# A change to a kernel

A Trainium2 kernel in raw Bass. Each change is traced through the code before it is run; then its result is given, and at the end why.

## The inputs

The reference program's inputs, by name, type and shape:

~~~text
x: float32 [16, 128, 512]
ctx_1024: float32 [16, 2048, 512]
L0_xattn_wq: float32 [512, 512]
L0_xattn_bq: float32 [512]
L0_xattn_wk: float32 [512, 512]
L0_xattn_bk: float32 [512]
L0_xattn_wv: float32 [512, 512]
L0_xattn_bv: float32 [512]
L0_xattn_wo: float32 [512, 512]
L0_xattn_bo: float32 [512]
L0_attn_in_proj_w: float32 [2048, 512]
L0_attn_conv_w: float32 [1024, 4]
L0_attn_conv_b: float32 [1024]
L0_attn_x_proj_w: float32 [64, 1024]
L0_attn_dt_proj_w: float32 [1024, 32]
L0_attn_dt_proj_b: float32 [1024]
L0_attn_A_log: float32 [1024, 16]
L0_attn_D: float32 [1024]
L0_attn_out_proj_w: float32 [512, 1024]
L0_attn_mlp_w1: float32 [2048, 512]
L0_attn_mlp_b1: float32 [2048]
L0_attn_mlp_w2: float32 [512, 2048]
L0_attn_mlp_b2: float32 [512]
L0_attn_norm1_w: float32 [512]
L0_ffn_cond: float32 [4, 2048, 256]
L0_ffn_mask: float32 [4, 2048]
L0_ffn_W_shared: float32 [512, 512]
L0_ffn_W_expert: float32 [512, 512]
L0_ffn_W_gate: float32 [512, 7]
L0_ffn_bias: float32 [512]
~~~

## The kernel

This version passes the check below. Parts that the changes do not touch are left out, as marked.

~~~python
from contextlib import ExitStack
import numpy as np
import concourse.bass as bass
from concourse import mybir
F32 = mybir.dt.float32
F32R = mybir.dt.float32r
ALU = mybir.AluOpType
ACT = mybir.ActivationFunctionType
AX = mybir.AxisListType
P = 128
LN_EPS = 1e-5
RMS_EPS = 1e-6
class Chain:
    def __init__(self, eng, sem):
        self.eng, self.sem, self.base, self.n = eng, sem, 0, 0
# ... lines 16 to 24 left out
def cross_attention(nc, x, wq_t, bq, ctx_t, wk_t, wv_t, bk, bv, bo, q_dram, attn_dram, x_dram, heads, semaphores):
# ... lines 26 to 47 left out
    with ExitStack() as ctx:
        def sb(name, shape, dt=F32):
            return ctx.enter_context(nc.sbuf_tensor(name, shape, dt))
        def sem(name):
            return semaphores.enter_context(nc.semaphore(name))
# ... lines 53 to 118 left out
        def block_cols(s):
            return slice(s * block_keys, (s + 1) * block_keys)
        def head_rows(j):
            return slice(j * hd, (j + 1) * hd)
# ... lines 123 to 186 left out
        def run_gpsimd(pool):
# ... lines 188 to 195 left out
            def low_part(n, slot):
                pool.wait_ge(c_hi_ready, n + 1)
                pool.tensor_tensor(c_lo[:, slot], c_raw[:], c_hi[:, slot].bitcast(F32),
                                   ALU.subtract).then_inc(c_lo_ready, 1)
# ... lines 200 to 222 left out
        def run_scalar(act):
            act.sem_inc(v_ready, chunks)
            def high_queries(i):
                for b in range(group):
                    act.wait_ge(turned, i * group + b + 1)
                    act.copy(xn_hi[i % 2][:, :, b * P:(b + 1) * P],
# ... lines 229 to 244 left out
            def batch(i):
                for s in range(blocks):
# ... lines 247 to 251 left out
                    for r in range(per_block):
# ... lines 253 to 257 left out
                        act.copy(v_sb[:, s * per_block + r, :], value_bank(s, r)).then_inc(v_ready, 1)
                for t in range(tiles):
# ... lines 260 to 266 left out
                    if t == 0:
                        act.wait_ge(proj_ready, (i + 1) * blocks * 2 * chunks)
                        act.copy(v_sb[:, tiles - 1, :], value_bank(blocks - 1, per_block - 1)).then_inc(v_ready, 1)
            with act.Fori(0, batches) as i:
                batch(i)
        def run_vector(dve):
# ... lines 273 to 277 left out
            def split_weights(n, loaded, hi, lo):
                dve.wait_ge(loaded, 16)
                raw = v_sb[:, n * chunks:(n + 1) * chunks, :]
                dve.tensor_copy(hi[:], raw).then_inc(weights_high, 1)
                dve.wait_ge(weights_high, n + 1)
                dve.tensor_tensor(lo[:], raw, hi[:].bitcast(F32), ALU.subtract).then_inc(weights_split, 1)
# ... lines 284 to 286 left out
            def normalise(i):
# ... lines 288 to 299 left out
                for b in range(group):
                    ins = dve.tensor_scalar(xn[:, b, :], x_sb[i][:, b, :], moments[:, b, 0:1],
                                            rstd[:, b:b + 1], ALU.subtract, ALU.mult)
                ins.then_inc(xn_ready, 1)
            def low_queries(i):
                for b in range(group):
                    cols = slice(b * P, (b + 1) * P)
                    dve.wait_ge(xn_hi_ready, i * group + b + 1)
                    dve.tensor_tensor(xn_lo[i % 2][:, :, cols], turned_ps[:, b, :].rearrange("p (k t) -> p k t", t=P),
                                      xn_hi[i % 2][:, :, cols].bitcast(F32), ALU.subtract).then_inc(xn_lo_ready, 1)
# ... lines 310 to 314 left out
            dve.tensor_tensor(wq_lo, wq, wq_hi.bitcast(F32), ALU.subtract).then_inc(wq_split, 1)
# ... lines 316 to 324 left out
            def split_queries(i):
# ... lines 326 to 328 left out
                dve.tensor_tensor(q_lo[:], q_raw[:], q_hi[:].bitcast(F32), ALU.subtract).then_inc(q_split, 1)
            def low_keys(n, s, g):
                dve.wait_ge(k_hi_ready, n * chunks + g + 1)
                dve.scalar_tensor_tensor(k_lo[:, g, block_cols(s)], proj[:, g % 2, :], bk_sb[:, g:g + 1],
                                         k_hi[:, g, block_cols(s)].bitcast(F32), ALU.add, ALU.subtract
# ... lines 334 to 341 left out
            def divide(i, g):
                n = i * chunks + g
                qs = slice(g * queries, (g + 1) * queries)
# ... lines 345 to 401 left out
        def run_tensor(pe):
# ... lines 403 to 413 left out
            def project_queries(i, g):
                if i * chunks + g >= 2:
                    pe.wait_ge(q_ready, i * chunks + g - 1)
                cols = slice(g * P, (g + 1) * P)
# ... lines 418 to 448 left out
            def project_k(i, s, g, first):
# ... lines 450 to 459 left out
                gs = slice(g * P, (g + 1) * P)
# ... lines 461 to 464 left out
            def project_v(i, s, r, part=None):
# ... lines 466 to 474 left out
                rs = slice(r * P, (r + 1) * P)
# ... lines 476 to 495 left out
            def score_tile(i, t):
                ts = slice(t * P, (t + 1) * P)
# ... lines 498 to 582 left out
def mamba(nc, x, attn_dram, wo_t, w_in_t, conv_w, conv_b, w_x_t, w_dt_t, dt_b, a_log, d_skip,
# ... lines 584 to 592 left out
    T = group * seq
    pairs = inner_chunks // 2
    SG = 2
    groups = states // SG
    units = groups * pairs
    rows = rank + 2 * states
    half = inner_chunks // 2
    LAST_PAIR_AT = units - groups
    assert seq == P and inner_chunks == 2 * chunks == 8 and rows == 64 and pairs == 4 and taps == 4
    assert steps % 2 == 0 and rank % 32 == 0
    PE_HEADS, PE_OUT_LAST, PE_TURN, PE_IN_X, PE_X, PE_DT = (0, 2), 3, 6, (8, 9, 10, 12), 16, (18, 21)
    PE_IN_Z, PE_OUT = (13, 14, 15, 17, 22, 23, 25, 26), (27, 29, 31)
    POOL_DT_U1, POOL_DT_H1, POOL_DT_U2, POOL_DT_U3, POOL_RSTD, POOL_OUT = 0, 3, 6, 8, 5, 11
    POOL_LOW = (26, 31)
    POOL_DT_H0 = 30
# ... lines 608 to 614 stand in the diff
    POOL_C, POOL_C_LAST = (10, 11, 12, 17, 19), (9, 12, 26, 28)
    C_BEHIND = 2
    bc_dram = nc.dram_tensor("bc_scratch", (steps, 2 * states, T), F32).ap()
    with ExitStack() as ctx:
        def sb(name, shape, dt=F32):
            return ctx.enter_context(nc.sbuf_tensor(name, shape, dt))
        def psum(name, shape):
            return ctx.enter_context(nc.psum_tensor(name, shape, F32))
        def sem(name):
            return semaphores.enter_context(nc.semaphore(name))
        xn = sb("b_xn", [P, 2, group, width])
        conv_w_sb, conv_b_sb = sb("b_conv_w", [P, inner_chunks, taps]), sb("b_conv_b", [P, inner_chunks])
        a_neg, d_sb = sb("b_a", [P, inner_chunks, states]), sb("b_d", [P, inner_chunks])
        ident = sb("b_ident", [P, P])
        zeros = sb("b_zeros", [P, SG * 2 * group])
# ... lines 630 to 703 left out
        def wait_for_c_product(eng, i, m):
            if m in on_pool(i):
                eng.wait_ge(y_part_pool, i * len(POOL_C) + on_pool(i).index(m) + 1)
# ... lines 707 to 716 left out
        def run_sync(sp, store_last, wait_for_scores, load_first):
# ... lines 718 to 721 left out
            for half_k in range(2):
                wait_for_scores(half_k)
                ks = slice(half_k * chunks // 2, (half_k + 1) * chunks // 2)
                sp.dma_start(wo[:, ks], wo_v[:, ks]).then_inc(wo_loaded, 16)
# ... lines 726 to 796 left out
        def run_gpsimd(pool, in_last_step):
# ... lines 798 to 812 left out
            def norm_rstd(j):
# ... lines 814 to 818 left out
                pool.tensor_tensor(shift_ln[:], zeros[:, 0:group], shift_ln[:], ALU.subtract).then_inc(shift_ready, 1)
# ... lines 820 to 825 left out
            def rounding_error(j, h):
                pool.wait_ge(rounded, j * 2 + h + 1)
                pool.tensor_tensor(e_neg[h], e_neg[h], e_round[h], ALU.subtract).then_inc(low_ready, 1)
# ... lines 829 to 838 left out
            def make_dt_u(j, par, p):
                pool.wait_ge(dt_ready, j * 2 + p // 2 + 1)
                pool.wait_ge(u_ready, j + 1)
                pair = slice(2 * p, 2 * p + 2)
# ... lines 843 to 846 left out
            def body(i, par, first, last):
                j = i + 1
                for m in range(units):
# ... lines 850 to 871 left out
                    if not last:
                        if m == POOL_RSTD:
                            norm_rstd(j)
                        if m in POOL_LOW:
                            rounding_error(j, POOL_LOW.index(m))
# ... lines 877 to 883 left out
        def run_scalar(act, in_last_step, attention_done):
# ... lines 885 to 904 left out
            def take_turned(j):
                for b in range(group):
                    act.wait_ge(turned, j * group + b + 1)
                    act.copy(xn_t[:, :, b * P:(b + 1) * P],
# ... lines 909 to 916 left out
            def silu_u(j, par):
                for h in range(2):
                    act.wait_ge(x_taken, j * pairs + (h + 1) * (pairs // 2))
                    hc = slice(h * half, (h + 1) * half)
                    ins = act.activation(u[:, par, hc, :], u[:, par, hc, :], ACT.Silu)
                ins.then_inc(u_ready, 1)
            def take_z(j, par, n):
                act.wait_ge(z_product, j * pairs + n + 1)
                act.copy(gate[par][:, 2 * n:2 * n + 2, :],
# ... lines 926 to 929 left out
            def take_dbc(j, first):
# ... lines 931 to 933 left out
                act.copy(dt_low[0:rank, :], work[0:rank, 0, 0:T])
                act.copy(bc_rows[rank:rows, :], work[rank:rows, 0, 0:T]).then_inc(dbc_ready, 1)
# ... lines 936 to 944 left out
            def exp_of_abs(j, h):
                act.wait_ge(abs_ready, j * 2 + h + 1)
                act.activation(e_neg[h], e_neg[h], ACT.Exp, scale=-1.0).then_inc(exp_ready, 1)
            def round_sum(j, h):
                act.wait_ge(exp_ready, j * 2 + h + 1)
                act.activation(e_round[h], e_neg[h], ACT.Copy, bias=1.0).then_inc(one_added, 1)
                act.wait_ge(one_added, j * 2 + h + 1)
                act.activation(e_round[h], e_round[h], ACT.Copy, bias=-1.0).then_inc(rounded, 1)
# ... lines 953 to 960 left out
                ins.then_inc(y_begun, 1)
            def front(j, par):
                layernorm(j, par)
                take_turned(j)
                act.wait_ge(x_half_loaded, X_HALF_LOADED)
                for n in range(pairs):
                    tap(j, par, n)
                act.wait_ge(loaded, LOADED)
                act.activation(a_neg[:], a_neg[:], ACT.Exp).then_inc(a_ready, 1)
                silu_u(j, par)
                take_z(j, par, 0)
                take_dbc(j, True)
                take_t(j, par, 0)
                exp_of_abs(j, 0)
# ... lines 975 to 982 stand in the diff
                for m in range(units):
                    p, g = m // groups, m % groups
                    if m in Y_BEGIN:
                        if first and m == Y_BEGIN[0]:
                            attention_done(act)
                        begin_sums(i, par, p)
                    if not first or m >= 2:
                        k, n = (i, m - 2) if m >= 2 else (i - 1, units + m - 2)
                        if n in on_pool(k):
                            act.wait_ge(scanned, k * units + n + 1)
                        else:
                            wait_for_c_product(act, k, n)
                    if m % (units // 2) == 0:
                        act.wait_ge(dt_ready, i * 2 + p // 2 + 1)
                    slot = decay[:, m % 2].rearrange("p (q t) -> p q t", t=seq)
                    act.copy(slot[:, :, 0], zeros[:])
                    for s in range(SG):
                        for cc in range(2):
                            c, q = 2 * p + cc, (s * 2 + cc) * group
# ... lines 1002 to 1008 stand in the diff
                    if first:
                        if m in ACT_FIRST_Z:
                            take_z(i, par, 1 + ACT_FIRST_Z.index(m))
                    else:
                        if m == ACT_SQUARES:
                            take_squares(i - 1)
                        if m == ACT_SCALE:
                            scale_out(i - 1)
                    if last:
                        in_last_step(m)
                        continue
                    if m == ACT_XN:
                        layernorm(j, 1 - par)
                    if m == ACT_XN_T:
                        take_turned(j)
                    if m in ACT_TAP:
                        tap(j, 1 - par, ACT_TAP.index(m))
# ... lines 1026 to 1029 left out
                    if m in ACT_ABS:
                        take_t(j, 1 - par, ACT_ABS.index(m))
                    if m in ACT_EXP:
                        exp_of_abs(j, ACT_EXP.index(m))
                    if m in ACT_ROUND:
                        round_sum(j, ACT_ROUND.index(m))
                    if m == ACT_LOG0:
                        log(j, 0)
                    if m in ACT_Z:
                        take_z(j, 1 - par, ACT_Z.index(m))
# ... lines 1040 to 1042 left out
        def run_vector(dve, divide_last):
# ... lines 1044 to 1067 left out
            def rounding_error(j, h):
                dve.wait_ge(rounded, j * 2 + h + 1)
                dve.tensor_tensor(e_neg[h], e_neg[h], e_round[h], ALU.subtract).then_inc(low_ready, 1)
# ... lines 1071 to 1079 left out
            def end_pair(i, par, p):
                dve.wait_ge(summed, i * units + (p + 1) * groups + 4)
                dve.wait_ge(gate_ready, i + 1)
                pair = slice(2 * p, 2 * p + 2)
# ... lines 1084 to 1087 left out
                dve.wait_ge(xn_ready, t + 1)
                if not last:
                    dve.wait_ge(dt_ready, t * 2 + 4)
                for b in range(group):
                    dve.wait_ge(out_ready, t * group + b + 1)
                    dve.tensor_tensor(mix[:, b, :], work[:, b, :], xn[:, par, b, :], ALU.add).then_inc(sum_ready, 1)
            def front(j, par):
                chain.base, chain.n = 0, 0
                for b in range(group):
                    add_heads(j, b, 2 - b)
                divide_last()
                dve.wait_ge(x_half_loaded, X_HALF_LOADED)
                for n in range(pairs):
                    convolve(j, par, n)
                dve.wait_ge(a_ready, 1)
# ... lines 1103 to 1109 stand in the diff
                chain.base, chain.n = (i + 1) * FRONT_LINKS, 0
                for m in range(units):
                    p, g = m // groups, m % groups
                    dve.wait_ge(decay_ready, i * units + m + 1)
                    dve.wait_ge(drive_ready, i * units + m + 1)
                    increments = drive[:, m % 4].rearrange("p n c t -> p (n c t)")
                    state = increments if m in on_pool(i) else decay[:, m % 2]
                    dve.tensor_tensor_scan(state, decay[:, m % 2], increments,
                                           0.0, ALU.mult, ALU.add).then_inc(scanned, 1)
                    if g == 0:
                        if p > 0:
                            end_pair(i, par, p - 1)
                        elif not first:
                            end_pair(i - 1, 1 - par, pairs - 1)
                    if m not in on_pool(i):
                        dve.wait_ge(scanned, i * units + m + 1)
                        if p == 0:
                            dve.wait_ge(bc_loaded[g], i * 32 + 32)
                        dve.tensor_tensor(drive[:, m % 4],
                                          decay[:, m % 2].rearrange("p (n c t) -> p n c t", c=2, t=T),
                                          bc[:, g, 1].unsqueeze(2).to_broadcast([P, SG, 2, T]),
# ... lines 1131 to 1136 stand in the diff
                        add_heads(j, DVE_X1.index(m), 2)
                    if m in DVE_CONV:
                        convolve(j, 1 - par, DVE_CONV.index(m))
                if not last:
                    assert chain.n == FRONT_LINKS, chain.n
            run_steps(dve, front, body, lambda: end_pair(steps - 1, 1, pairs - 1))
            return lambda: add_input(steps - 1, 1, True)
        def run_tensor(pe, values_last):
            pe.sem_inc(summed, 4)
            pe.wait_ge(ready, 7)
            pe.wait_ge(wo_loaded, WO_LOADED)
            def project_heads(j, b, first):
                if b == 0:
                    pe.wait_ge(attn_loaded, j * 16 + 16)
                    if not first:
# ... lines 1152 to 1234 left out
            def body(i, par, first, last):
                j = i + 1
                for m in range(units):
# ... lines 1238 to 1247 left out
                    if not last:
                        if m in PE_HEADS:
                            project_heads(j, PE_HEADS.index(m), False)
                        if m == PE_TURN:
                            turn(j, 1 - par)
                        if m in PE_IN_X:
                            project_in_x(j, PE_IN_X.index(m))
                        if m == PE_X:
                            project_x(j, 1 - par)
                        if m in PE_DT:
                            project_dt(j, PE_DT.index(m))
                        if m in PE_IN_Z:
                            project_in_z(j, PE_IN_Z.index(m) // 2, PE_IN_Z.index(m) % 2)
                    if m in PE_OUT:
                        project_out(i, par, PE_OUT.index(m), last)
# ... lines 1263 to 1265 left out
            return lambda: project_out(steps - 1, 1, pairs - 1, True), sum_added
        return run_sync, run_gpsimd, run_scalar, run_vector, run_tensor
def feed_forward(nc, x1_dram, zm_dram, w1_t, b1, w2_t, b2, norm_w, w_gate, w_shared_t, w_expert_t, bias, out, semaphores):
    batches, _, width = x1_dram.shape
    hidden = w2_t.shape[0]
    gates = w_gate.shape[1]
    chunks, hidden_chunks = width // P, hidden // P
    group = 2
    steps = batches // group
    T = group * P
    LOWEST = -3.4e38
    LAG = 3
    GATES_READY = 3
    piece = 2
    pieces = hidden_chunks // piece
# ... lines 1281 to 1286 stand in the diff
        def sb(name, shape, dt=F32):
            return ctx.enter_context(nc.sbuf_tensor(name, shape, dt))
        def psum(name, shape):
            return ctx.enter_context(nc.psum_tensor(name, shape, F32))
        def sem(name):
            return semaphores.enter_context(nc.semaphore(name))
        mix = sb("c_mix", [P, group, width])
        b2_sb, norm_sb, bias_sb = sb("c_b2", [P, width]), sb("c_norm", [P, width]), sb("c_bias", [P, width])
        w_g, w_g_parts = sb("c_w_g", [P, chunks, gates]), sb("c_w_g_parts", [P, chunks, 2, 8], F32R)
        mean_sq = sb("c_mean_sq", [P, group])
        rms_rstd, rstd = sb("c_rms_rstd", [P, group]), sb("c_rstd", [P, group])
        stats, moments = sb("c_stats", [P, group, 6]), sb("c_moments", [P, group, 2])
        top = sb("c_top", [P, group, 8])
        neg_top, exps, exp_sum = sb("c_neg_top", [P, group]), sb("c_exps", [P, group, 8]), sb("c_exp_sum", [P, group])
        two, two_sum, token_weight = sb("c_two", [P, group, 2]), sb("c_two_sum", [P, group]), sb("c_tw", [P, group])
        wait_taker = sb("c_wait_taker", [P, 1])
        w1_hi = sb("c_w1_hi", [P, chunks, hidden], F32R)
        with nc.sbuf_tensor("c_w1_raw", [P, chunks, hidden], F32) as w1_raw:
# ... lines 1305 to 1309 left out
        logits, b1_sb = sb("c_logits", [P, group, 8]), sb("c_b1", [P, hidden_chunks])
        zm = sb("c_zm", [P, 2, group, width])
        zm_hi, zm_lo = sb("c_zm_hi", [P, chunks, T], F32R), sb("c_zm_lo", [P, chunks, T], F32R)
        w2_hi = sb("c_w2_hi", [P, hidden_chunks, width], F32R)
        with nc.sbuf_tensor("c_w2_raw", [P, hidden_chunks, width], F32) as w2_raw:
            pass
        w2_lo = sb("c_w2_lo", [P, hidden_chunks, width], F32R)
        w_s_hi = sb("c_w_s_hi", [P, chunks, width], F32R)
        with nc.sbuf_tensor("c_w_s_raw", [P, chunks, width], F32) as w_s_raw:
            pass
        w_s_lo = sb("c_w_s_lo", [P, chunks, width], F32R)
        w_e_hi = sb("c_w_e_hi", [P, chunks, width], F32R)
        with nc.sbuf_tensor("c_w_e_raw", [P, chunks, width], F32) as w_e_raw:
            pass
        w_e_lo = sb("c_w_e_lo", [P, chunks, width], F32R)
        with nc.sbuf_tensor("c_squares", [P, width], F32) as squares_raw:
            pass
        xf_hi, xf_lo = sb("c_xf_hi", [P, chunks, T], F32R), sb("c_xf_lo", [P, chunks, T], F32R)
        h_hi = sb("c_h_hi", [P, 4, T], F32R)
        with nc.sbuf_tensor("c_h", [P, 4, T], F32) as h:
            pass
        h_lo = sb("c_h_lo", [P, 4, T], F32R)
        xf = sb("c_xf", [P, group, width])
        out_sb = x1 = xf
        squares = squares_raw[:]
        acc = psum("c_acc", [P, group, 512])
        experts_ps = psum("c_experts_ps", [P, 2, 512])
        turned_ps = psum("c_turned_ps", [P, group, 512])
        ring = psum("c_ring", [P, 2, 512])
        ready = sem("c_ready")
        zm_loaded, x1_loaded = sem("c_zm_loaded"), sem("c_x1_loaded")
        w1_loaded = (sem("c_w1_even_loaded"), sem("c_w1_odd_loaded"))
        w2_loaded = (sem("c_w2_even_loaded"), sem("c_w2_odd_loaded"))
# ... lines 1343 to 1348 stand in the diff
        h_used = sem("c_h_used")
        zm_biased = sem("c_zm_biased")
        mix_ready, squared, rms_ready = sem("c_mix_ready"), sem("c_squared"), sem("c_rms")
        x2_ready = sem("c_x2_ready")
        moments_ready, rstd_ready, xf_ready = sem("c_moments_ready"), sem("c_rstd_ready"), sem("c_xf_ready")
        xf_turned, xf_hi_ready, xf_lo_ready = sem("c_xf_turned"), sem("c_xf_hi_ready"), sem("c_xf_lo_ready")
        experts_high, experts_split = sem("c_experts_high"), sem("c_experts_split")
        gate_ready, gate_taken, w_g_split = sem("c_gate_ready"), sem("c_gate_taken"), sem("c_w_g_split")
        logits_ready, exp_ready = sem("c_logits_ready"), sem("c_exp_ready")
        ffn_ready, ffn_taken = sem("c_ffn_ready"), sem("c_ffn_taken")
        out_stored = sem("c_out_stored")
        dve_order = sem("c_dve_order")
        x1_v, zm_v, out_v = (t.rearrange("(s b) t d -> s t b d", b=group) for t in (x1_dram, zm_dram, out))
        def run_steps(eng, body):
            body(0, 0, True, False)
# ... lines 1364 to 1370 left out
        def piece_cols(n):
            return slice(n * piece * P, (n + 1) * piece * P)
        def piece_rows(n):
            return slice(n * piece, (n + 1) * piece)
        def load_w2(sp, n):
            sp.dma_start(w2_raw[:, piece_rows(n), :], w2_v[:, piece_rows(n), :]).then_inc(w2_loaded[n % 2], 16)
        def load_first(sp, wait_for_scan, wait_for_sum):
            for n in range(pieces):
# ... lines 1379 to 1387 left out
        def high_w1(act, m):
            if m in ACT_HIGH:
                n = ACT_HIGH.index(m)
                act.wait_ge(w1_loaded[n % 2], (n // 2 + 1) * 16)
                act.copy(w1_hi[:, :, piece_cols(n)], w1_raw[:, :, piece_cols(n)]).then_inc(w1_high, 1)
        def low_w1(pool, n):
            cols = piece_cols(n)
            pool.wait_ge(w1_high, n + 1)
            pool.tensor_tensor(w1_lo[:, :, cols], w1_raw[:, :, cols], w1_hi[:, :, cols].bitcast(F32),
                               ALU.subtract).then_inc(w1_split, 1)
        def first_low_w1(pool, m):
            if m in POOL_LOW:
                low_w1(pool, POOL_LOW.index(m))
        def run_sync(sp, store_last_zm):
# ... lines 1402 to 1404 left out
            for n in range(2, pieces):
# ... lines 1406 to 1411 left out
            sp.dma_start(w_s_raw[:], w_shared_t.rearrange("(k p) o -> p k o", p=P)).then_inc(experts_loaded, 16)
            sp.dma_start(x1[:], x1_v[0]).then_inc(x1_loaded, 16)
            for dst, src in ((w_g[:], w_gate.rearrange("(k p) o -> p k o", p=P)),
                             (w_e_raw[:], w_expert_t.rearrange("(k p) o -> p k o", p=P))):
                sp.dma_start(dst, src).then_inc(experts_loaded, 16)
# ... lines 1417 to 1427 left out
            for b in range(group):
                sp.wait_ge(ffn_taken, (steps - 1) * group + b + 2)
                sp.dma_start(out_v[steps - 1, :, b], out_sb[:, b]).then_inc(out_stored, 16)
            sp.wait_ge(out_stored, 16 * (steps + group))
        CONSTS_LOADED, EXPERTS_LOADED = 3 * 16, 3 * 16
        def run_gpsimd(pool, weigh_last):
            pool.memset(ident[:], 0.0).then_inc(ready, 1)
            pool.memset(eps_ln[:], LN_EPS).then_inc(ready, 1)
            pool.memset(eps_rms[:], RMS_EPS).then_inc(ready, 1)
            pool.memset(minus_half[:], -0.5).then_inc(ready, 1)
            pool.memset(logits[:], LOWEST).then_inc(ready, 1)
            pool.wait_ge(ready, 5)
            pool.affine_select(out=ident[:], in_=ident[:], compare_op=ALU.not_equal, fill=1.0, base=0,
                               pattern=[[-1, P]], channel_multiplier=1).then_inc(ready, 1)
            for n in range(len(POOL_LOW), pieces):
# ... lines 1443 to 1449 stand in the diff
            low_w2(1)
# ... lines 1451 to 1456 stand in the diff
                        ks = slice(2 * n, 2 * n + 2)
                        pool.wait_ge(experts_high, 2 * e + n + 1)
                        pool.tensor_tensor(lo[:, ks, :], raw[:, ks, :], hi[:, ks, :].bitcast(F32),
                                           ALU.subtract).then_inc(experts_split, 1)
            def make_rstd(n, out, variance, eps, done, at=slice(0, group)):
                pool.tensor_tensor(out[:, at], variance, eps[:, at], ALU.add).then_inc(done, 1)
                pool.wait_ge(done, n * 2 + 1)
                pool.tensor_tensor(out[:, at], out[:, at], minus_half[:, at], ALU.pow).then_inc(done, 1)
            def tail(t):
                ones = [slice(b, b + 1) for b in range(group)]
                for b in range(group):
                    pool.wait_ge(squared, t * group + b + 1)
                    make_rstd(t + b, rms_rstd, mean_sq[:, ones[b]], eps_rms, rms_ready, ones[b])
                for b in range(group):
                    pool.wait_ge(moments_ready, t + b + 1)
                    make_rstd(t + b, rstd, moments[:, ones[b], 1], eps_ln, rstd_ready, ones[b])
            def body(t, par, first, last):
                pool.wait_ge(consts_loaded, CONSTS_LOADED)
                pool.wait_ge(zm_turned, (t + 1) * group)
# ... lines 1476 to 1482 stand in the diff
                pool.wait_ge(squared, (t + 1) * group)
                make_rstd(t, rms_rstd, mean_sq[:], eps_rms, rms_ready)
                pool.wait_ge(moments_ready, t + 1)
                make_rstd(t, rstd, moments[:, :, 1], eps_ln, rstd_ready)
            run_steps(pool, body)
        def run_scalar(act, take_last_squares, scale_last):
            act.sem_inc(h_ready, 2)
            def take_zm(i):
                for b in range(group):
                    act.wait_ge(zm_turned, i * group + b + 1)
                    act.copy(zm_hi[:, :, b * P:(b + 1) * P],
                             turned_ps[:, b, :].rearrange("p (k t) -> p k t", t=P)).then_inc(zm_hi_ready, 1)
            def take_squares(t):
                for b in range(group):
                    act.wait_ge(mix_ready, t * group + b + 1 + group)
                    act.activation(squares, mix[:, b, :], ACT.Square, scale=float(width) ** -0.5,
                                   accum_out=mean_sq[:, b:b + 1]).then_inc(squared, 1)
                    act.wait_ge(squared, t * group + b + 1)
            def take_xf(t):
                for b in range(group):
                    act.wait_ge(xf_turned, t * group + b + 1)
                    cols, turned = slice(b * P, (b + 1) * P), turned_ps[:, b, :].rearrange("p (k t) -> p k t", t=P)
                    act.copy(xf_hi[:, :, cols], turned).then_inc(xf_hi_ready, 1)
            def exponentials(t):
                act.wait_ge(logits_ready, t + 1)
                for b in range(group):
# ... lines 1509 to 1514 stand in the diff
            def body(i, par, first, last):
                for m in range(hidden_chunks):
                    act.wait_ge(h_product, i * hidden_chunks + m + 1)
                    act.wait_ge(h_used, i * hidden_chunks + m + 1)
# ... lines 1519 to 1526 stand in the diff
                    if m == ACT_XF:
                        take_xf(i - 1)
                    if m == ACT_EXP:
                        exponentials(i - 1)
                if not last:
                    take_zm(i + 1)
            def tail(t):
                take_squares(t)
                take_xf(t)
                for b in range(group):
                    act.wait_ge(logits_ready, t + b + 1)
                    act.activation(exps[:, b, :], top[:, b, :], ACT.Exp, bias=neg_top[:, b:b + 1],
                                   accum_out=exp_sum[:, b:b + 1]).then_inc(exp_ready, 1)
            run_steps(act, body)
            tail(steps - 1)
        def run_vector(dve, add_last_input):
            chain = Chain(dve, dve_order)
            dve.sem_inc(h_lo_ready, 4)
            dve.sem_inc(mix_ready, group)
            dve.sem_inc(ffn_taken, 1)
            dve.wait_ge(ready, 6)
            TAIL_LINKS = group + 11
# ... lines 1549 to 1566 stand in the diff
                    dve.wait_ge(zm_hi_ready, i * group + b + 1)
                    dve.tensor_tensor(zm_lo[:, :, cols], turned_ps[:, b, :].rearrange("p (k t) -> p k t", t=P),
                                      zm_hi[:, :, cols].bitcast(F32), ALU.subtract).then_inc(zm_lo_ready, 1)
            def split_h(i, m):
                n = i * hidden_chunks + m
                dve.wait_ge(h_ready, n + 1 + 2)
                dve.wait_ge(h_used, n + 1)
                dve.tensor_copy(h_hi[:, m % 4, :], h[:, m % 4, :]).then_inc(h_hi_ready, 1)
                dve.wait_ge(h_hi_ready, n + 1)
                dve.tensor_tensor(h_lo[:, m % 4, :], h[:, m % 4, :], h_hi[:, m % 4, :].bitcast(F32),
                                  ALU.subtract).then_inc(h_lo_ready, 1)
            def add_mlp(t, par):
                dve.wait_ge(h_used, (t + 1) * hidden_chunks + 4)
                dve.wait_ge(ffn_taken, t * group + 1)
                dve.wait_ge(zm_biased, t + 1)
# ... lines 1582 to 1599 left out
            def make_xf(t):
                dve.wait_ge(rstd_ready, t * 2 + 2)
                dve.wait_ge(out_stored, t * 16 + 16)
                for b in range(group):
                    ins = dve.tensor_scalar(xf[:, b, :], mix[:, b, :], moments[:, b, 0:1], rstd[:, b:b + 1],
                                            ALU.subtract, ALU.mult)
# ... lines 1606 to 1609 left out
            def split_xf(t, b):
                cols = slice(b * P, (b + 1) * P)
                dve.wait_ge(xf_hi_ready, t * group + b + 1)
                dve.tensor_tensor(xf_lo[:, :, cols], turned_ps[:, b, :].rearrange("p (k t) -> p k t", t=P),
                                  xf_hi[:, :, cols].bitcast(F32), ALU.subtract).then_inc(xf_lo_ready, 1)
            def take_gate(t):
                dve.wait_ge(gate_ready, t + 1)
                parts = turned_ps[:, 0, 0:group * 16].rearrange("p (b n e) -> p b n e", n=2, e=8)
                chain(dve.tensor_copy(logits[:, :, 0:gates], parts[:, :, 0, 0:gates]))
                dve.tensor_tensor(logits[:, :, 0:gates], logits[:, :, 0:gates], parts[:, :, 1, 0:gates], ALU.add
# ... lines 1620 to 1624 left out
                chain(ins)
                dve.tensor_scalar(neg_top[:], top[:, :, 0], -1.0, None, ALU.mult).then_inc(logits_ready, 1)
            def weigh(t):
                dve.wait_ge(exp_ready, t + 1)
                chain(dve.reciprocal(exp_sum[:], exp_sum[:]))
                chain(dve.tensor_tensor(two[:], exps[:, :, 0:2], exp_sum[:].unsqueeze(2).to_broadcast([P, group, 2]),
                                        ALU.mult))
                chain(dve.tensor_reduce(two_sum[:], two[:], AX.X, ALU.add))
                chain(dve.reciprocal(two_sum[:], two_sum[:]))
                chain(dve.tensor_tensor(two[:], two[:], two_sum[:].unsqueeze(2).to_broadcast([P, group, 2]), ALU.mult))
                chain(dve.tensor_reduce(token_weight[:], two[:], AX.X, ALU.add))
            def finish(t, b):
                dve.wait_ge(ffn_ready, t * group + b + 1)
                chain(dve.scalar_tensor_tensor(out_sb[:, b, :], experts_ps[:, 1, :], token_weight[:, b:b + 1],
                                               mix[:, b, :], ALU.mult, ALU.add))
# ... lines 1640 to 1659 stand in the diff
                        dve.wait_ge(consts_loaded, CONSTS_LOADED)
                    if m == DVE_X2:
                        make_x2(i - 1)
                    if m == DVE_XF:
                        make_xf(i - 1)
                    if m == DVE_LOW:
                        for b in range(group):
                            split_xf(i - 1, b)
                    if m == DVE_GATE:
                        take_gate(i - 1)
                    if m == DVE_WEIGHTS:
                        weigh(i - 1)
                    if m in DVE_OUT:
                        finish(i - 1, DVE_OUT.index(m))
                assert chain.n == (0 if first else TAIL_LINKS), chain.n
                if not last:
                    split_zm(i + 1)
            def tail(t, par):
                ones = [slice(b, b + 1) for b in range(group)]
                def add(b):
                    dve.wait_ge(h_used, (t + 1) * hidden_chunks + 4 - (2 if b == 0 else 0))
# ... lines 1681 to 1694 left out
                def normalise(b):
                    dve.wait_ge(rstd_ready, (t + b) * 2 + 2)
                    dve.wait_ge(out_stored, t * 16 + 16)
                    dve.tensor_scalar(xf[:, b, :], mix[:, b, :], moments[:, b, 0:1], rstd[:, b:b + 1],
                                      ALU.subtract, ALU.mult).then_inc(xf_ready, 1)
# ... lines 1700 to 1702 left out
                def choose(b):
                    dve.wait_ge(gate_ready, t + b + 1)
                    parts = turned_ps[:, b, 0:16].rearrange("p (n e) -> p n e", e=8)
                    chain(dve.tensor_copy(logits[:, b, 0:gates], parts[:, 0, 0:gates]))
                    dve.tensor_tensor(logits[:, b, 0:gates], logits[:, b, 0:gates], parts[:, 1, 0:gates], ALU.add
# ... lines 1708 to 1747 left out
        def run_tensor(pe, project_last_out, sum_added):
# ... lines 1749 to 1759 left out
            def first_product(i, m, first):
                if m == 0:
                    pe.wait_ge(zm_lo_ready, (i + 1) * group)
                if first and m % piece == 0:
                    pe.wait_ge(w1_split, m // piece + 1)
                pe.wait_ge(h_ready, i * hidden_chunks + m + 1)
                cols = slice(m * P, (m + 1) * P)
# ... lines 1767 to 1771 left out
            def second_product(i, m, first):
# ... lines 1773 to 1776 left out
                if first and m % piece == 0:
                    pe.wait_ge(w2_split, m // piece + 1)
                pe.wait_ge(h_lo_ready, i * hidden_chunks + m + 1 + 4)
                for b in range(group):
                    rows = slice(b * P, (b + 1) * P)
                    for n, (a, w) in enumerate(((h_hi, w2_hi), (h_lo, w2_hi), (h_hi, w2_lo))):
                        ins = pe.matmul(acc[:, b, :], a[:, m % 4, rows], w[:, m, :], start=(m == 0 and n == 0),
                                        stop=(m == hidden_chunks - 1 and n == 2))
# ... lines 1785 to 1791 left out
            def gate(t):
                pe.wait_ge(w_g_split, GATES_READY)
                pe.wait_ge(xf_lo_ready, (t + 1) * group)
                for b in range(group):
                    cols, at = slice(b * P, (b + 1) * P), b * 16
                    for k in range(chunks):
                        pe.matmul(turned_ps[:, 0, at:at + 16], xf_hi[:, k, cols],
                                  w_g_parts[:, k].rearrange("p n e -> p (n e)"), start=(k == 0), stop=False)
                    for k in range(chunks):
                        ins = pe.matmul(turned_ps[:, 0, at:at + 8], xf_lo[:, k, cols], w_g_parts[:, k, 0, :],
                                        start=False, stop=(k == chunks - 1))
                ins.then_inc(gate_ready, 1)
            def shared(t, b):
                pe.wait_ge(ffn_taken, t * group + b + 1)
                pe.wait_ge(experts_split, 4)
                cols = slice(b * P, (b + 1) * P)
                for n, (a, w) in enumerate(((xf_hi, w_s_hi), (xf_hi, w_s_lo), (xf_lo, w_s_hi))):
# ... lines 1809 to 1811 left out
            def expert(t, b):
                cols = slice(b * P, (b + 1) * P)
                for n, (a, w) in enumerate(((xf_hi, w_e_hi), (xf_hi, w_e_lo), (xf_lo, w_e_hi))):
# ... lines 1815 to 1820 left out
            def body(i, par, first, last):
                for m in range(hidden_chunks):
# ... lines 1823 to 1831 left out
                    if m in PE_SHARED:
                        shared(i - 1, PE_SHARED.index(m))
                    if m in PE_EXPERT:
                        expert(i - 1, PE_EXPERT.index(m))
# ... lines 1836 to 1838 left out
                for m in range(hidden_chunks - LAG, hidden_chunks):
                    second_product(i, m, first)
            def tail(t):
                def last_products(b):
                    for m in range(hidden_chunks - LAG, hidden_chunks):
                        pe.wait_ge(h_lo_ready, t * hidden_chunks + m + 1 + 4)
                        for n, (a, w) in enumerate(((h_hi, w2_hi), (h_lo, w2_hi), (h_hi, w2_lo))):
                            ins = pe.matmul(acc[:, b, :], a[:, m % 4, b * P:(b + 1) * P], w[:, m, :], start=False,
                                            stop=(m == hidden_chunks - 1 and n == 2))
# ... lines 1848 to 1853 left out
                def gate_one(b):
                    cols = slice(b * P, (b + 1) * P)
                    pe.wait_ge(xf_lo_ready, t * group + b + 1)
                    for k in range(chunks):
                        pe.matmul(turned_ps[:, b, 0:16], xf_hi[:, k, cols],
                                  w_g_parts[:, k].rearrange("p n e -> p (n e)"), start=(k == 0), stop=False)
                    for k in range(chunks):
                        ins = pe.matmul(turned_ps[:, b, 0:8], xf_lo[:, k, cols], w_g_parts[:, k, 0, :],
# ... lines 1862 to 1869 left out
                def expert_high(b):
# ... lines 1871 to 1873 left out
                    products(tail_banks(b)[1], b, ((xf_hi, w_e_hi), (xf_hi, w_e_lo)), True, False)
                def experts_rest(b):
                    shared_ps, expert_ps = tail_banks(b)
                    products(expert_ps, b, ((xf_lo, w_e_hi),), False, True).then_inc(ffn_ready, 1)
                    products(shared_ps, b, ((xf_hi, w_s_hi), (xf_hi, w_s_lo), (xf_lo, w_s_hi)), True, True
# ... lines 1879 to 1968 left out
~~~

## The check

Each version is built for the chip and then run in the instruction-level simulator with its race detector on. The run must end, and the outputs must be finite and agree with the reference within bounds. A version can fail by a data race, a semaphore race, a deadlock, NaN or inf, wrong values, a read of memory that it has not written, or a refusal by the build. The simulator fills memory that was never written with NaN and refuses most reads of bytes that still belong to an earlier tile.

## Change 1, to the kernel above

~~~diff
--- before.py
+++ after.py
@@ -608,7 +608,7 @@
     ACT_LOG1, ACT_SQUARES, ACT_XN, ACT_XN_T, ACT_SCALE, ACT_TAP, ACT_U = 1, 8, 7, 9, 13, (11, 12, 14, 16), 17
     ACT_Z, ACT_DBC, ACT_ABS, ACT_EXP = (18, 20, 26, 29), 19, (22, 25), (23, 28)
     ACT_ROUND, ACT_LOG0, ACT_GATE = (24, 30), 27, 4
-    ACT_FIRST_Z = (0, 1, 2)
+    ACT_FIRST_Z, ACT_FIRST_LOG1 = (0, 1, 2), 3
     DVE_SUM, DVE_X1, DVE_CONV = 5, (2, 4), (11, 12, 13, 15)
     Y_BEGIN = (2, 10, 18, 26)
     LATE_GROUPS = 3
@@ -975,8 +975,6 @@
                 round_sum(j, 0)
                 take_t(j, par, 1)
                 log(j, 0)
-                exp_of_abs(j, 1)
-                round_sum(j, 1)
                 act.wait_ge(a_ready, 2)
             def body(i, par, first, last):
                 j = i + 1
@@ -1002,7 +1000,10 @@
                             ins = act.activation(slot[:, q:q + group, 1:], by_batch(dt[:, par, c, :])[:, :, 1:], ACT.Exp,
                                                  scale=a_neg[:, c, g * SG + s:g * SG + s + 1])
                     ins.then_inc(decay_ready, 1)
-                    if m == ACT_LOG1:
+                    if first and m == ACT_FIRST_LOG1 - 2:
+                        exp_of_abs(i, 1)
+                        round_sum(i, 1)
+                    if m == (ACT_FIRST_LOG1 if first else ACT_LOG1):
                         log(i, 1)
                     if m == ACT_GATE:
                         silu_gate(i, par)
@@ -1103,7 +1104,6 @@
                 dve.tensor_scalar(a_neg[:], a_neg[:], -1.0, None, ALU.mult).then_inc(a_ready, 1)
                 rounding_error(j, 0)
                 first_dt(j, par)
-                rounding_error(j, 1)
                 assert chain.n == FRONT_LINKS
             def body(i, par, first, last):
                 j = i + 1
@@ -1131,6 +1131,8 @@
                                           ALU.mult).then_inc(y_part, 1)
                     if not first and m == DVE_SUM:
                         add_input(i - 1, 1 - par, False)
+                    if first and m == 1:
+                        rounding_error(i, 1)
                     if last:
                         continue
                     if m in DVE_X1:
@@ -1281,6 +1283,7 @@
     assert gates == 7 and steps % 2 == 0
     PE_TURN, PE_GATE, PE_SHARED, PE_EXPERT = 6, 8, (9, 12), (11, 13)
     ACT_SQUARES, ACT_XF, ACT_EXP, ACT_SCALE = 1, 7, 10, 2
+    ACT_EXPERTS = (12, 13, 14, 15)
     ACT_HIGH, POOL_LOW, LATE = (8, 9, 10, 11, 12, 13, 14, 15), (14, 17, 20, 23), 25
     DVE_ADD, DVE_X2, DVE_XF, DVE_LOW, DVE_GATE, DVE_WEIGHTS, DVE_OUT = 0, 3, 5, 7, 9, 11, (11, 14)
     with ExitStack() as ctx:
@@ -1343,6 +1346,7 @@
         consts_loaded, experts_loaded = sem("c_consts_loaded"), sem("c_experts_loaded")
         b1_loaded, w1_high = sem("c_b1_loaded"), sem("c_w1_high")
         w1_split, w2_high, w2_split = sem("c_w1_split"), sem("c_w2_high"), sem("c_w2_split")
+        w2_high_late = sem("c_w2_high_late")
         zm_turned, zm_hi_ready, zm_lo_ready = sem("c_zm_turned"), sem("c_zm_hi_ready"), sem("c_zm_lo_ready")
         h_product, h_ready = sem("c_h_product"), sem("c_h_ready")
         h_hi_ready, h_lo_ready = sem("c_h_hi_ready"), sem("c_h_lo_ready")
@@ -1443,7 +1447,10 @@
                 low_w1(pool, n)
             def low_w2(n):
                 rows = piece_rows(n)
-                pool.wait_ge(w2_high, n + 1)
+                if n < 2:
+                    pool.wait_ge(w2_high, n + 1)
+                else:
+                    pool.wait_ge(w2_high_late, n - 1)
                 pool.tensor_tensor(w2_lo[:, rows, :], w2_raw[:, rows, :], w2_hi[:, rows, :].bitcast(F32),
                                    ALU.subtract).then_inc(w2_split, 1)
             low_w2(0)
@@ -1451,6 +1458,12 @@
             weigh_last()
             for n in range(2, pieces):
                 low_w2(n)
+            def clear_gate():
+                pool.memset(w_g_parts[:].bitcast(F32), 0.0).then_inc(w_g_split, 1)
+            def low_gate():
+                pool.wait_ge(w_g_split, 2)
+                pool.tensor_tensor(w_g_parts[:, :, 1, 0:gates], w_g[:], w_g_parts[:, :, 0, 0:gates].bitcast(F32),
+                                   ALU.subtract).then_inc(w_g_split, 1)
             def low_experts():
                 for e, (raw, hi, lo) in enumerate(((w_s_raw, w_s_hi, w_s_lo), (w_e_raw, w_e_hi, w_e_lo))):
                     for n in range(2):
@@ -1476,7 +1489,9 @@
                 pool.tensor_tensor(zm[:, par], zm[:, par], b2_sb[:].unsqueeze(1).to_broadcast([P, group, width]),
                                    ALU.add).then_inc(zm_biased, 1)
                 if first:
+                    clear_gate()
                     low_experts()
+                    low_gate()
                 if last:
                     tail(t)
                     return
@@ -1509,6 +1524,17 @@
                     ins = act.activation(exps[:, b, :], top[:, b, :], ACT.Exp, bias=neg_top[:, b:b + 1],
                                          accum_out=exp_sum[:, b:b + 1])
                 ins.then_inc(exp_ready, 1)
+            def high_w2(n):
+                act.wait_ge(w2_loaded[n % 2], (n // 2 + 1) * 16)
+                act.copy(w2_hi[:, piece_rows(n), :], w2_raw[:, piece_rows(n), :]).then_inc(w2_high_late, 1)
+            def high_expert(n):
+                act.wait_ge(experts_loaded, EXPERTS_LOADED)
+                raw, hi = ((w_s_raw, w_s_hi), (w_e_raw, w_e_hi))[n // 2]
+                ks = slice(n % 2 * 2, n % 2 * 2 + 2)
+                act.copy(hi[:, ks, :], raw[:, ks, :]).then_inc(experts_high, 1)
+            def high_gate():
+                act.wait_ge(w_g_split, 1)
+                act.copy(w_g_parts[:, :, 0, 0:gates], w_g[:]).then_inc(w_g_split, 1)
             take_zm(0)
             take_last_squares()
             act.wait_ge(b1_loaded, 16)
@@ -1519,8 +1545,14 @@
                     act.activation(h[:, m % 4, :], ring[:, m % 2, 0:T], ACT.Gelu,
                                    bias=b1_sb[:, m:m + 1]).then_inc(h_ready, 1)
                     if first:
+                        if m % piece == 0 and m // piece + 2 < pieces:
+                            high_w2(m // piece + 2)
                         if m == ACT_SCALE:
                             scale_last()
+                        if m in ACT_EXPERTS:
+                            high_expert(ACT_EXPERTS.index(m))
+                        if m == ACT_EXPERTS[-1]:
+                            high_gate()
                         continue
                     if m == ACT_SQUARES:
                         take_squares(i - 1)
@@ -1549,18 +1581,6 @@
             def high_w2(n):
                 dve.wait_ge(w2_loaded[n % 2], (n // 2 + 1) * 16)
                 dve.tensor_copy(w2_hi[:, piece_rows(n), :], w2_raw[:, piece_rows(n), :]).then_inc(w2_high, 1)
-            def high_experts():
-                dve.wait_ge(experts_loaded, EXPERTS_LOADED)
-                for raw, hi in ((w_s_raw, w_s_hi), (w_e_raw, w_e_hi)):
-                    for n in range(2):
-                        dve.tensor_copy(hi[:, 2 * n:2 * n + 2, :], raw[:, 2 * n:2 * n + 2, :]).then_inc(experts_high, 1)
-            def split_gate():
-                dve.memset(w_g_parts[:].bitcast(F32), 0.0).then_inc(w_g_split, 1)
-                dve.wait_ge(w_g_split, 1)
-                dve.tensor_copy(w_g_parts[:, :, 0, 0:gates], w_g[:]).then_inc(w_g_split, 1)
-                dve.wait_ge(w_g_split, 2)
-                dve.tensor_tensor(w_g_parts[:, :, 1, 0:gates], w_g[:], w_g_parts[:, :, 0, 0:gates].bitcast(F32),
-                                  ALU.subtract).then_inc(w_g_split, 1)
             def split_zm(i):
                 for b in range(group):
                     cols = slice(b * P, (b + 1) * P)
@@ -1640,20 +1660,15 @@
                 dve.tensor_tensor(out_sb[:, b, :], out_sb[:, b, :], experts_ps[:, 0, :], ALU.add
                                   ).then_inc(ffn_taken, 1)
             split_zm(0)
+            high_w2(0)
             add_last_input()
-            for n in range(2):
-                high_w2(n)
+            high_w2(1)
             def body(i, par, first, last):
                 if not first:
                     chain.base, chain.n = (i - 1) * TAIL_LINKS, 0
                 for m in range(hidden_chunks):
                     split_h(i, m)
                     if first:
-                        if m % piece == 0 and m // piece + 2 < pieces:
-                            high_w2(m // piece + 2)
-                        if m == hidden_chunks - 1:
-                            high_experts()
-                            split_gate()
                         continue
                     if m == DVE_ADD:
                         add_mlp(i - 1, 1 - par)
~~~

### Trace

1. The diff in order.
- `ACT_FIRST_LOG1 = 3` is new.
- The mamba scalar `front` loses `exp_of_abs(j, 1)` and `round_sum(j, 1)`. They return in `body` at first, m == 1, and `log(i, 1)` moves to m == 3 there (`e_neg[1]`, `e_round[1]`, `exp_ready`, `one_added`, `rounded`, `log_ready`).
- The vector `rounding_error(·, 1)` moves from `front` to first, m == 1 (`low_ready`).
- `ACT_EXPERTS` and the semaphore `w2_high_late` are new.
- `low_w2` waits on `w2_high` for n < 2, else on `w2_high_late`.
- Pool gains `clear_gate` and `low_gate` (`w_g_parts`, `w_g_split`).
- Scalar gains `high_w2`, `high_expert` and `high_gate`. Vector loses these jobs except `high_w2(0)` and `high_w2(1)`, and `high_w2(0)` now precedes `add_last_input()`.

2. Can the mamba move form a wait cycle? ACT at m=0 and m=1 increments `decay_ready` to 1 and 2. At m=1 it then waits `abs_ready >= 2`. `take_t(j, par, 1)` still stands in `front`, before the body, so that producer kept its place. The exp and both additions follow, each behind its own semaphore, and `rounded` reaches 2. DVE at m=1 needs decay 2 and drive 2, does its scan and C product, then waits `rounded >= 2`. ACT's m=1 work needs nothing from DVE's m=1. ACT at m=3 waits for the product of unit 1, which DVE issues before `rounding_error`. No cycle among these printed lines.

3. Is the second half of `dt` late for a reader? `dt_ready >= 2` is waited for by ACT at m=16 (`p // 2 + 1` with p=2) and by Pool's `make_dt_u` for p=2, at `POOL_DT_U2 = 6`. `POOL_DT_H1 = 3` may also need it, its body being left out. Even then, ACT's log at m=3 needs unit 1's product and drive 2, which are work from before Pool's m=3 provided that drives are made at their own unit. The body of that Pool loop is left out. DVE's `first_dt` stayed before the moved call, and until now ran before ACT's body log at m=1, so it could not need the second log.

4. Counts and increments of `low_ready`: DVE supplies 1 in front and 2 at m=1. Pool's first increment is for j=1 at m=26, behind `rounded >= 3`, produced by ACT at m=24, after ACT's log at m=3. No other increment can meet the earlier wait. `e_neg[1]` is next written by `take_t` at m=25 on ACT, long after that log. `rounding_error` has no `chain` call, so the assert on `FRONT_LINKS` keeps its count.

5. Do the W2 waits line up? With the hidden size giving 16 chunks (m runs to 15 for `ACT_EXPERTS[-1]`), pieces = 8. DVE increments `w2_high` for n=0 and 1, and Pool waits for 1 and 2. ACT does n = m//2+2 at m = 0, 2, ..., 10, so n = 2..7, with `w2_high_late` 1..6. Pool waits n-1 = 1..6. Each semaphore has one producer, which rules out a late piece standing in for an early one. The load thresholds are (n//2+1)*16: n=2 needs 32 on the even semaphore, n=7 needs 64 on the odd one, unchanged.

6. Raw and low share storage: `w2_raw` is opened, closed and followed by `w2_lo` of equal size. Pool's write of `w2_lo` rows happens only after the copy that reads the same raw rows: `pool.wait_ge(w2_high_late, n - 1)`. The same holds for experts: `experts_high` 1..4 from ACT at m=12..15, in the order w_s 0, w_s 1, w_e 0, w_e 1, matching `2 * e + n + 1`.

7. Could PE starve? `second_product(m)` needs `w2_split >= m//2+1`. For m=4 that is piece 2, copied by ACT at m=0. For m=14 it is piece 7, copied at m=10. PE lags by 3, so ACT is always able to reach its copy first. ACT's m needs only `first_product(m)` and `h_used`. Closed, if the loads arrive.

8. Do the loads depend on something ACT now delays? ACT at m=0 waits for load 2, and `scale_last()` comes only at m=2. If sync stored the last zm before issuing load 2, that would be a cycle. Likewise a sync wait on `w2_high` above 2 would never be met. Lines 1402 to 1404 and 1406 to 1411 are left out, so neither can be shown. This stays a risk, not a finding.

9. `high_w2(0)` before `add_last_input()`: DVE now waits `w2_loaded[0] >= 16` before the final sum. If load 0 waited for that sum, DVE would block for ever. `load_first(sp, wait_for_scan, wait_for_sum)` is mostly left out. On memory, `add_last_input` reads `work` and `b_xn` half 1. `b_xn` opens the printed mamba allocations with 8192 bytes per partition. `c_w2_hi` comes after `c_w1_hi` and its low half (32768 each) and about 27 KiB of others, near 92 KiB. It cannot meet `b_xn` if the bases agree. Whether mamba's output weights or y, read by PE's last product, lie there is not printed.

10. Gate split: Pool's `clear_gate` brings `w_g_split` to 1, ACT waits 1 and copies (2), Pool waits 2 and subtracts (3), and PE waits `GATES_READY = 3`. The memset covers both parts with column 7, so PE's 8-wide reads are defined. ACT writes part 0 after the memset. Pool's subtract on part 1 sits behind ACT's increment, which itself followed the memset. `w_g` is loaded under `experts_loaded >= 48`, all three DMAs, and ACT waited for that at m=12. Pool's read of `w_g` is ordered through ACT's increment.

11. Does the earlier memset hit mamba storage still used by `scale_last`? Pool reaches the body only after `low_w2(7)`, hence after ACT's m=10, eight chunks after `scale_last` at m=2. It is also past `weigh_last()`. That wait closes it.

12. Can Pool and ACT block each other? Pool does `clear_gate`, then `low_experts` (ACT m=12..15), then `low_gate`. ACT's `high_gate` at m=15 waits for the clear, which precedes `low_experts`. No cycle. All operands are SBUF, legal for both engines; fp32 to F32R copies on ACT and F32R subtracts on Pool already occur in `high_w1` and `low_w1`. One more semaphore is used; the Trainium skill gives 256 per NeuronCore in its overview page, and the total cannot be formed here.

13. Weighing: every printed count and order agrees. The riskiest access is DVE's early write of `w2_hi` piece 0 and its wait on `w2_loaded[0]`, whose guard is in left-out lines. Next is ACT's wait for load 2 ahead of `scale_last`. For the new gate access the closing line is `act.wait_ge(w_g_split, 1)`. The forecast is a pass, with deadlock as the main alternative.

Verdict before the run: it passes the check (chance of passing: 69 in 100).

### Result

The version passed the check.

## Why change 1 passed

A near version failed with a semaphore race:

~~~text
SemaphoreRace: Activation (I-4496) increments semaphore 223:c_w2_high from 2 to 3 and is not ordered after Pool (I-1665)'s wait for it >= 2, which can be met by DVE (I-7943) (incremented it to 2) and also by this update: on hardware the wait may pass after either.
~~~

From that version to this one:

~~~diff
--- before.py
+++ after.py
@@ -1347,4 +1347,5 @@
         b1_loaded, w1_high = sem("c_b1_loaded"), sem("c_w1_high")
         w1_split, w2_high, w2_split = sem("c_w1_split"), sem("c_w2_high"), sem("c_w2_split")
+        w2_high_late = sem("c_w2_high_late")
         zm_turned, zm_hi_ready, zm_lo_ready = sem("c_zm_turned"), sem("c_zm_hi_ready"), sem("c_zm_lo_ready")
         h_product, h_ready = sem("c_h_product"), sem("c_h_ready")
@@ -1447,5 +1448,8 @@
             def low_w2(n):
                 rows = piece_rows(n)
-                pool.wait_ge(w2_high, n + 1)
+                if n < 2:
+                    pool.wait_ge(w2_high, n + 1)
+                else:
+                    pool.wait_ge(w2_high_late, n - 1)
                 pool.tensor_tensor(w2_lo[:, rows, :], w2_raw[:, rows, :], w2_hi[:, rows, :].bitcast(F32),
                                    ALU.subtract).then_inc(w2_split, 1)
@@ -1523,5 +1527,5 @@
             def high_w2(n):
                 act.wait_ge(w2_loaded[n % 2], (n // 2 + 1) * 16)
-                act.copy(w2_hi[:, piece_rows(n), :], w2_raw[:, piece_rows(n), :]).then_inc(w2_high, 1)
+                act.copy(w2_hi[:, piece_rows(n), :], w2_raw[:, piece_rows(n), :]).then_inc(w2_high_late, 1)
             def high_expert(n):
                 act.wait_ge(experts_loaded, EXPERTS_LOADED)
~~~

The easiest place to break is the W2 split, where the high copies now come from two engines. DVE makes pieces 0 and 1. ACT makes pieces 2 to 7, the first after `act.wait_ge(w2_loaded[n % 2], (n // 2 + 1) * 16)`. No printed wait holds ACT back until Pool has passed its wait for piece 1.

In the near version ACT's copy also incremented `w2_high`. Pool's wait for 2, likely `low_w2(1)`, could then be met by DVE's second increment or by ACT's first one added to DVE's first. The message names this set: Activation takes `c_w2_high` from 2 to 3, unordered after Pool's wait for >= 2. In the second case Pool would subtract a piece 1 of `w2_hi` not yet written, and its `w2_lo` write would overwrite the raw rows DVE still has to copy (not run).

The separate semaphore prevents this: `pool.wait_ge(w2_high_late, n - 1)` for n >= 2, with `.then_inc(w2_high_late, 1)` on ACT. `w2_high` then counts DVE alone to 2, and `w2_high_late` counts ACT alone to 6. The rule comes from the message: an increment must not be able to meet an earlier wait when it is ordered neither after that wait nor after the increments that the wait counted. `w_g_split` has two incrementing engines but is safe, since each increment before the last is waited for by the engine that makes the next.

On a chip. No chip run of this version is shown, and a pass in the simulator leaves that open.

The trace in hindsight. The forecast was right. Step 5 decided it: "Each semaphore has one producer", with counts 1, 2 and 1 to 6, which recount correctly. Step 7 is false in "ACT's m needs only `first_product(m)` and `h_used`". ACT's progress in the first step also needs `w2_loaded` for its copies at m = 0, 2, ..., 10, `experts_loaded` at 48 from m=12, `w_g_split` at 1 at m=15, and whatever `scale_last()` waits for at m=2; the feared starvation still does not arise. Steps 8 and 9 rested on left-out lines of the sync queue and the allocations. The pass settles, for the simulator, that neither load order deadlocks and that no overlap races. Step 13 ranked those doubts above the W2 handover that the near version shows to be the fragile point.

To carry over. When part of a counted series of increments moves to another engine, check whether the new engine's first increment can meet an older wait on that semaphore in place of one that the wait counts; if nothing orders it after that wait, or after the increments that the wait counts, a semaphore of its own cures that.
